# A change to a kernel

A Trainium2 kernel in raw Bass. Each change is traced through the code before it is run; then its result is given, and at the end why.

## The inputs

From the reference program:

~~~python
kernel_name = 'mk_cond_resid_d2_seqx_r8_6b4e1d'
~~~

The reference program's inputs, by name, type and shape:

~~~text
x: float32 [8, 128, 128]
cond_1024: float32 [8, 128]
L0_cond_gate_w: float32 [384, 4]
L0_cond_gate_b: float32 [4]
L0_cond_time_w: float32 [128, 8]
L0_cond_time_b: float32 [8]
L0_cond_ew1: float32 [4, 128, 512]
L0_cond_eb1: float32 [4, 512]
L0_cond_ew2: float32 [4, 512, 128]
L0_cond_eb2: float32 [4, 128]
L0_cond_sw1: float32 [128, 512]
L0_cond_sb1: float32 [512]
L0_cond_sw2: float32 [512, 128]
L0_cond_sb2: float32 [128]
L1_cond_base_up: float32 [128, 128]
L1_cond_base_down: float32 [128, 128]
L1_cond_ln_gamma: float32 [128]
L1_cond_ln_beta: float32 [128]
L1_cond_W1: float32 [128, 128]
L1_cond_bias1: float32 [128]
L1_cond_W2: float32 [128, 4096]
L1_cond_bias2: float32 [4096]
~~~

## The kernel

This version passes the check below.

~~~python
import math
from contextlib import ExitStack
import concourse.bass as bass
from concourse import mybir
ALU = mybir.AluOpType
ACT = mybir.ActivationFunctionType
AX = mybir.AxisListType
F32 = mybir.dt.float32
F32R = mybir.dt.float32r
EPS = 1e-5
def regions(T):
    third = T // 3
    rest = T - 2 * third
    return (0, 0, third), (2 * third, third, rest), (third, third + rest, third)
def moe_lowrank_kernel(nc, xT_d, w_d, cols_d, rows_d, base_d, W2_d, b2_d, out_d):
    D, B, T = xT_d.shape
    NE = w_d.shape[0]
    E = NE - 1
    SHARED = E
    NC = w_d.shape[2] // (2 * D)
    H = NC * 128
    R, QD = b2_d.shape
    Q = QD // D
    REGIONS = regions(T)
    HEAD, PROP = REGIONS[0][2], REGIONS[1][2]
    SPAN = {0: (0, T), 1: (0, HEAD + PROP), 2: (HEAD, T), 3: (0, T), SHARED: (0, T)}
    HALVES = 2
    HB = B // HALVES
    ORDER = (SHARED, 0, 3, 1, 2)
    CHUNKS = HALVES * NE * NC
    LAG = 3
    NZ, NH = 3, 5
    HALF_ROWS = HB * R
    STEP = 128 + HB
    def unit(i):
        u = i // NC
        return u // NE, ORDER[u % NE], i % NC, u
    with ExitStack() as ctx:
        def sb(name, shape, dt=F32):
            return ctx.enter_context(nc.sbuf_tensor(name, shape, dt))
        def pb(name):
            return ctx.enter_context(nc.psum_tensor(name, [128, 512], F32))
        def sem(name):
            return ctx.enter_context(nc.semaphore(name))
        xT = sb("xT", [128, B, T])
        w = sb("w", [128, NE, 2, H])
        cols = sb("cols", [128, cols_d.shape[1]])
        rows = sb("rows", [8, rows_d.shape[1]])
        base = sb("base", [128, 2, 128])
        W2 = sb("W2", [128, R, QD])
        b2 = sb("b2", [2 * HALF_ROWS, QD])
        EB1 = B
        EB2 = EB1 + NE * NC
        BIAS1 = EB2 + NE
        GAMMA, BETA = BIAS1 + 1, BIAS1 + 2
        GW = BETA + 1
        TW = GW + 3 * E
        OWN = TW + 2 * E
        condT = cols[:, 0:B]
        gw = cols[:, GW:TW].rearrange("p (k e) -> p k e", k=3)
        tw = cols[:, TW:OWN]
        own = cols[0:2 * HALF_ROWS, OWN:OWN + HB]
        W1 = cols[:, OWN + HB:OWN + HB + 128]
        cond = rows[:, 0:128]
        gate_b = rows[0:1, 128:128 + E]
        time_b = rows[0:1, 128 + E:128 + 3 * E]
        ident = rows[:, 128 + 3 * E:128 + 3 * E + 8]
        order_mask = rows[:, 136 + 3 * E:136 + 3 * E + 2 * E * E].rearrange("p (e t j) -> p e t j", e=E, t=2)
        down, upT = base[:, 0, :], base[:, 1, :]
        w_hi, w_lo = sb("w_hi", [128, NE, 2, H], F32R), sb("w_lo", [128, NE, 2, H], F32R)
        x_hi, x_lo = sb("x_hi", [128, B, T], F32R), sb("x_lo", [128, B, T], F32R)
        W2_hi, W2_lo = sb("W2_hi", [128, R, QD], F32R), sb("W2_lo", [128, R, QD], F32R)
        wide = sb("wide", [128, R * STEP], F32R)
        h = sb("h", [128, NH, 512])
        h_hi, h_lo = sb("h_hi", [128, NH, 512], F32R), sb("h_lo", [128, NH, 512], F32R)
        acc = sb("acc", [128, B, T])
        mid = sb("mid", [128, B, T])
        oT = sb("oT", [128, B, T])
        ones = sb("ones", [8, 128])
        table_probe = sb("table_probe", [1, 1])
        sums = sb("sums", [128, 3, B])
        joint = sb("joint", [128, 3, B])
        pooled = sb("pooled", [128, 3, B])
        sil = sb("sil", [128, 4, B])
        mod_s = sb("mod_s", [8, 2 * E])
        lg = sb("lg", [8, 7, E])
        sc = sb("sc", [8, 6])
        cmp = sb("cmp", [8, E, 2, E])
        cmpm = sb("cmpm", [8, E, 2, E])
        wdiag = sb("wdiag", [8, B, E])
        wbc = sb("wbc", [128, B, E])
        br = sb("br", [128, 5, B])
        powers = sb("powers", [128, 1 + B + E])
        stats = sb("stats", [8, 6])
        mv = sb("mv", [8, 4])
        cn = sb("cn", [8, 128])
        cT = sb("cT", [128, B])
        hc = sb("hc", [128, B])
        part = sb("part", [2 * HALF_ROWS, QD])
        lr = sb("lr", [2 * HALF_ROWS, Q, D])
        spread = sb("spread", [2 * HALF_ROWS, 2, HB, D])
        WM = sb("WM", [128, B, 128])
        WO = sb("WO", [128, B, 128])
        half_neg, inv_e, base_e = powers[0:8, 0:1], powers[:, 1:1 + B], powers[0:8, 1 + B:1 + B + E]
        Z = [pb(f"Z{i}") for i in range(NZ)]
        Y = [pb(f"Y{i}") for i in range(2)]
        S = [pb(f"S{i}") for i in range(3)]
        x_in = [sem(f"x_in{i}") for i in range(HALVES)]
        w_in = [sem(f"w_in{k}") for k in range(2 * NE)]
        cols_in = sem("cols_in")
        rows_in = sem("rows_in")
        base_in = sem("base_in")
        W2_in = [sem(f"W2_in{c}") for c in range(2)]
        b2_in = sem("b2_in")
        out_done = sem("out_done")
        consts_ok = sem("consts_ok")
        rstd_ok = sem("rstd_ok")
        w_lo_pool = sem("w_lo_pool")
        W2_lo_ok = sem("W2_lo_ok")
        spread_ok = sem("spread_ok")
        cnT_ok = sem("cnT_ok")
        hpre_ok = sem("hpre_ok")
        logit_ok = sem("logit_ok")
        wbc_ok = sem("wbc_ok")
        adapt_ok = sem("adapt_ok")
        merge_ok = sem("merge_ok")
        z_ok = sem("z_ok")
        y_ok = sem("y_ok")
        mid_ok = sem("mid_ok")
        o_ok = sem("o_ok")
        exp_sil = sem("exp_sil")
        probed = sem("probed")
        x0_hi = sem("x0_hi")
        hc_ok = sem("hc_ok")
        exp_ok = sem("exp_ok")
        h_ok = sem("h_ok")
        hi_ok = sem("hi_ok")
        last_hi = sem("last_hi")
        midg_ok = sem("midg_ok")
        ln_step = sem("ln_step")
        cn_ok = sem("cn_ok")
        cT_ok = sem("cT_ok")
        x1_hi = sem("x1_hi")
        x1_lo = sem("x1_lo")
        x_lo_ok = sem("x_lo_ok")
        w_hi_ok = sem("w_hi_ok")
        w_hi_act = sem("w_hi_act")
        w_lo_ok = sem("w_lo_ok")
        W2_hi_ok = sem("W2_hi_ok")
        pool_step = sem("pool_step")
        sil_step = sem("sil_step")
        gate_step = sem("gate_step")
        nmax_ok = sem("nmax_ok")
        shifted_ok = sem("shifted_ok")
        logits_read = sem("logits_read")
        wdiag_ok = sem("wdiag_ok")
        wbc_copied = sem("wbc_copied")
        br_step = sem("br_step")
        xb_ok = sem("xb_ok")
        wide_ok = sem("wide_ok")
        part_ok = sem("part_ok")
        lr_ok = sem("lr_ok")
        merged = sem("merged")
        lo_ok = sem("lo_ok")
        acc_ok = sem("acc_ok")
        acc_early = sem("acc_early")
        o_copied = sem("o_copied")
        ACT_HI = (0, 1, 5, 7, 9)
        DVE_LO = 1
        def w_part(tile, k):
            return tile[:, ORDER[k // 2], k % 2, :]
        def wait_hi(eng, k):
            if k in ACT_HI:
                eng.wait_ge(w_hi_act, ACT_HI.index(k) + 1)
            else:
                eng.wait_ge(w_hi_ok, k - sum(j < k for j in ACT_HI) + 1)
        def wait_split(eng, k):
            if k < DVE_LO:
                eng.wait_ge(w_lo_ok, k + 1)
            else:
                eng.wait_ge(w_lo_pool, k - DVE_LO + 1)
        def half(hf):
            return slice(hf * HB, (hf + 1) * HB)
        PIECES = ((0, HB), (HB, HB + HB // 2), (HB + HB // 2, B))
        MID_BANK = (S[0], S[1], Z[0])
        OUT_BANK = (S[2], Z[1], Z[2])
        block = ctx.enter_context(nc.Block())
        @block.sync
        def _(sp):
            def load_w(k):
                e, f = ORDER[k // 2], k % 2
                sp.dma_start(w[:, e, f, :], w_d[e, :, f * H:(f + 1) * H]).then_inc(w_in[k], 16)
            sp.dma_start(rows[:], rows_d).then_inc(rows_in, 16)
            sp.dma_start(xT[:, half(0), :], xT_d[:, half(0), :]).then_inc(x_in[0], 16)
            load_w(0)
            sp.dma_start(cols[:], cols_d).then_inc(cols_in, 16)
            load_w(1)
            sp.dma_start(xT[:, half(1), :], xT_d[:, half(1), :]).then_inc(x_in[1], 16)
            for k in range(2, 2 * NE):
                load_w(k)
            for c in range(2):
                rs = slice(c * R // 2, (c + 1) * R // 2)
                sp.dma_start(W2[:, rs, :], W2_d[:, rs, :]).then_inc(W2_in[c], 16)
            sp.dma_start(base[:], base_d).then_inc(base_in, 16)
            for hf in range(HALVES):
                sp.dma_start(b2[hf * HALF_ROWS:(hf + 1) * HALF_ROWS, :],
                             b2_d.unsqueeze(1).broadcast_to([R, HB, QD])).then_inc(b2_in, 16)
            for n, (b0, b1) in enumerate(PIECES):
                sp.wait_ge(o_copied, n + 1)
                sp.dma_start(out_d[:, b0:b1, :], oT[:, b0:b1, :]).then_inc(out_done, 16)
            sp.wait_ge(out_done, 16 * len(PIECES))
        @block.gpsimd
        def _(pool):
            pool.memset(wide[:].bitcast(F32), 0.0).then_inc(consts_ok, 1)
            pool.memset(half_neg, -0.5).then_inc(consts_ok, 1)
            pool.memset(inv_e, math.exp(-1)).then_inc(consts_ok, 1)
            pool.memset(base_e, math.e).then_inc(consts_ok, 1)
            pool.memset(ones[:], 1.0).then_inc(consts_ok, 1)
            pool.wait_ge(ln_step, 3)
            pool.wait_ge(consts_ok, 4)
            pool.tensor_tensor(mv[:, 3:4], mv[:, 2:3], half_neg, ALU.pow).then_inc(rstd_ok, 1)
            pool.wait_ge(cols_in, 16)
            pool.tensor_tensor(sil[:, 0, :], inv_e, condT, ALU.pow).then_inc(exp_sil, 1)
            def weight_lo(k):
                wait_hi(pool, k)
                pool.tensor_tensor(w_part(w_lo, k), w_part(w, k), w_part(w_hi, k).bitcast(F32),
                                   ALU.subtract).then_inc(w_lo_pool, 1)
            def add_bias(hf, src):
                xs = half(hf)
                for g, (_, p0, n) in enumerate(REGIONS):
                    pool.tensor_tensor(acc[:, xs, p0:p0 + n], src[:, xs, p0:p0 + n],
                                       br[:, g, xs].unsqueeze(2).broadcast_to([128, HB, n]),
                                       ALU.add).then_inc(xb_ok, 1)
            for k in range(DVE_LO, 5):
                weight_lo(k)
            pool.wait_ge(shifted_ok, 1)
            pool.tensor_tensor(lg[:, 2, :], base_e, lg[:, 0, :], ALU.pow).then_inc(exp_ok, 1)
            for k in range(5, 2 * NE):
                weight_lo(k)
            pool.wait_ge(x1_hi, 1)
            pool.tensor_tensor(x_lo[:, half(1), :], xT[:, half(1), :], x_hi[:, half(1), :].bitcast(F32),
                               ALU.subtract).then_inc(x1_lo, 1)
            for r in range(R):
                pool.wait_ge(W2_hi_ok, r + 1)
                pool.tensor_tensor(W2_lo[:, r, :], W2[:, r, :], W2_hi[:, r, :].bitcast(F32),
                                   ALU.subtract).then_inc(W2_lo_ok, 1)
            pool.wait_ge(br_step, 5)
            add_bias(1, xT)
            pool.wait_ge(lr_ok, 1)
            for k, q in ((0, 3), (1, 0)):
                pool.tensor_tensor(spread[:, k], lr[:, q, :].unsqueeze(1).broadcast_to([2 * HALF_ROWS, HB, D]),
                                   own.unsqueeze(2).broadcast_to([2 * HALF_ROWS, HB, D]),
                                   ALU.mult).then_inc(spread_ok, 1)
            pool.wait_ge(acc_ok, NE)
            add_bias(0, acc)
        @block.scalar
        def _(act):
            def weight_hi(k):
                act.wait_ge(w_in[k], 16)
                nc.scalar.activation(w_part(w_hi, k), w_part(w, k), ACT.Copy).then_inc(w_hi_act, 1)
            act.wait_ge(consts_ok, 5)
            nc.scalar.activation(table_probe[:], ones[0:1, 0:1], ACT.Gelu).then_inc(probed, 1)
            act.wait_ge(x_in[0], 16)
            nc.scalar.activation(x_hi[:, half(0), :], xT[:, half(0), :], ACT.Copy).then_inc(x0_hi, 1)
            weight_hi(0)
            weight_hi(1)
            act.wait_ge(cols_in, 16)
            act.wait_ge(hpre_ok, 1)
            nc.scalar.activation(hc[:], S[2][:, 0:B], ACT.Gelu, bias=cols[:, BIAS1:BIAS1 + 1]).then_inc(hc_ok, 1)
            def gelu(i):
                _, e, c, _ = unit(i)
                lo, hi = SPAN[e]
                n = HB * (hi - lo)
                act.wait_ge(z_ok, i + 1)
                if i >= NH:
                    act.wait_ge(lo_ok, i - NH + 1)
                b = EB1 + e * NC + c
                nc.scalar.activation(h[:, i % NH, 0:n], Z[i % NZ][:, 0:n], ACT.Gelu_apprx_tanh,
                                     bias=cols[:, b:b + 1]).then_inc(h_ok, 1)
            def hidden_hi(i):
                _, e, _, _ = unit(i)
                lo, hi = SPAN[e]
                n = HB * (hi - lo)
                act.wait_ge(h_ok, i + 1)
                if i >= NH:
                    act.wait_ge(y_ok, i - NH + 1)
                nc.scalar.activation(h_hi[:, i % NH, 0:n], h[:, i % NH, 0:n], ACT.Copy).then_inc(hi_ok, 1)
            weight_at = {3: 5, 6: 7, 8: 9}
            gelu(0)
            hidden_hi(0)
            gelu(1)
            for i in range(2, CHUNKS - 1):
                gelu(i)
                hidden_hi(i - 1)
                if i in weight_at:
                    weight_hi(weight_at[i])
            hidden_hi(CHUNKS - 2)
            gelu(CHUNKS - 1)
            for n, (b0, b1) in enumerate(PIECES):
                act.wait_ge(mid_ok, n + 1)
                nc.scalar.activation(mid[:, b0:b1, :].rearrange("p b t -> p (b t)"),
                                     MID_BANK[n][:, 0:(b1 - b0) * T], ACT.Gelu).then_inc(midg_ok, 1)
        @block.tensor
        def _(pe):
            def warm_up(products):
                pe.wait_ge(consts_ok, 1)
                for _ in range(products):
                    pe.matmul(Y[0][:], wide[:, 0:128], wide[:, 0:512], start=True, stop=True)
            def cond_turned():
                pe.wait_ge(rows_in, 16)
                pe.wait_ge(cn_ok, 1)
                pe.transpose(S[1][:, 0:B], cn[:], ident).then_inc(cnT_ok, 1)
            def cond_hidden():
                pe.wait_ge(cols_in, 16)
                pe.wait_ge(cT_ok, 1)
                pe.matmul(S[2][:, 0:B], W1, cT[:], start=True, stop=True).then_inc(hpre_ok, 1)
            def z_product(i):
                hf, e, c, _ = unit(i)
                lo, hi = SPAN[e]
                n = hi - lo
                if c == 0 and i > 0:
                    wait_split(pe, 2 * ORDER.index(e))
                    pe.wait_ge((x_lo_ok, x1_lo)[hf], 1)
                if i >= NZ:
                    pe.wait_ge(h_ok, i - NZ + 1)
                o = Z[i % NZ][:, 0:HB * n].rearrange("p (b t) -> p b t", b=HB)
                xs = half(hf)
                ws = slice(c * 128, (c + 1) * 128)
                if i == 0:
                    pe.wait_ge(x0_hi, 1)
                    wait_hi(pe, 0)
                pe.matmul(o, w_hi[:, e, 0, ws], x_hi[:, xs, lo:hi], start=True, stop=False)
                if i == 0:
                    pe.wait_ge(x_lo_ok, 1)
                pe.matmul(o, w_hi[:, e, 0, ws], x_lo[:, xs, lo:hi], start=False, stop=False)
                if i == 0:
                    wait_split(pe, 0)
                pe.matmul(o, w_lo[:, e, 0, ws], x_hi[:, xs, lo:hi], start=False, stop=True).then_inc(z_ok, 1)
            def y_product(i):
                _, e, c, u = unit(i)
                lo, hi = SPAN[e]
                n = HB * (hi - lo)
                if c == 0:
                    wait_split(pe, 2 * ORDER.index(e) + 1)
                    if u >= 2:
                        pe.wait_ge(acc_ok, u - 1)
                pe.wait_ge(lo_ok, i + 1)
                o = Y[u % 2][:, 0:n]
                s = i % NH
                ws = slice(c * 128, (c + 1) * 128)
                pe.matmul(o, w_hi[:, e, 1, ws], h_hi[:, s, 0:n], start=(c == 0), stop=False)
                pe.matmul(o, w_lo[:, e, 1, ws], h_hi[:, s, 0:n], start=False, stop=False)
                pe.matmul(o, w_hi[:, e, 1, ws], h_lo[:, s, 0:n], start=False, stop=(c == NC - 1)).then_inc(y_ok, 1)
            def logits():
                pe.wait_ge(consts_ok, 5)
                pe.wait_ge(sil_step, 3)
                pe.matmul(S[0][0:8, 8:8 + 2 * E], sil[:, 3, :], tw, start=True, stop=False)
                pe.matmul(S[0][0:8, 8:8 + 2 * E], ones[0:1, 0:8], time_b, start=False, stop=True)
                pe.wait_ge(pool_step, 7)
                for k in range(3):
                    pe.matmul(S[0][0:8, 0:E], pooled[:, k, :], gw[:, k, :], start=(k == 0), stop=False)
                pe.matmul(S[0][0:8, 0:E], ones[0:1, 0:8], gate_b, start=False, stop=True).then_inc(logit_ok, 1)
            def spread_weights():
                pe.wait_ge(wdiag_ok, 1)
                pe.matmul(S[1][:, 0:B * E], ones[:], wdiag[:].rearrange("p b e -> p (b e)"),
                          start=True, stop=True).then_inc(wbc_ok, 1)
            def adaptive(r0, r1):
                pe.wait_ge(wide_ok, 2)
                pe.wait_ge(logits_read, 1)
                for r in range(r0, r1):
                    pe.wait_ge(W2_lo_ok, r + 1)
                    ws = wide[:, r * 128:(r + 1) * 128]
                    pe.matmul(S[0][:], ws, W2_hi[:, r, :], start=(r == 0), stop=False)
                    mm = pe.matmul(S[0][:], ws, W2_lo[:, r, :], start=False, stop=(r == R - 1))
                if r1 == R:
                    mm.then_inc(adapt_ok, 1)
            def merge(m):
                hf, kind = m % 2, m // 2
                rr = slice(hf * HALF_ROWS, (hf + 1) * HALF_ROWS)
                pe.wait_ge(spread_ok, kind + 1)
                if m == 0:
                    pe.wait_ge(wbc_copied, 1)
                elif m == 1:
                    pe.wait_ge(hc_ok, 1)
                else:
                    pe.wait_ge(merged, m - 1)
                pe.matmul(S[1 + m % 2][:], lr[rr, 2 - kind, :], spread[rr, kind].rearrange("p b n -> p (b n)"),
                          start=True, stop=True).then_inc(merge_ok, 1)
            def mid_product(n):
                b0, b1 = PIECES[n]
                if n == 0:
                    pe.wait_ge(xb_ok, 6)
                    pe.wait_ge(lr_ok, 1)
                    pe.wait_ge(merged, 2)
                elif n == 1:
                    pe.wait_ge(acc_early, 1)
                    pe.wait_ge(merged, 3)
                else:
                    pe.wait_ge(acc_ok, HALVES * NE)
                for b in range(b0, b1):
                    j = b - b0
                    mm = pe.matmul(MID_BANK[n][:, j * T:(j + 1) * T], WM[:, b, :], acc[:, b, :], start=True, stop=True)
                mm.then_inc(mid_ok, 1)
            def out_product(n):
                b0, b1 = PIECES[n]
                pe.wait_ge(midg_ok, n + 1)
                pe.wait_ge(merged, 4)
                for b in range(b0, b1):
                    j = b - b0
                    mm = pe.matmul(OUT_BANK[n][:, j * T:(j + 1) * T], WO[:, b, :], mid[:, b, :], start=True, stop=True)
                mm.then_inc(o_ok, 1)
            side = {4: [logits], 11: [spread_weights],
                    28: [lambda: merge(0)], 29: [lambda: merge(1)], 32: [lambda: merge(2)], 33: [lambda: merge(3)],
                    CHUNKS + 1: [lambda: mid_product(0)]}
            for r in range(R):
                side[15 + r] = [lambda r=r: adaptive(r, r + 1)]
            warm_up(6)
            cond_turned()
            warm_up(2)
            cond_hidden()
            for i in range(CHUNKS + LAG):
                if i < CHUNKS:
                    z_product(i)
                for job in side.get(i, []):
                    job()
                if i >= LAG:
                    y_product(i - LAG)
            out_product(0)
            mid_product(1)
            mid_product(2)
            out_product(1)
            out_product(2)
        @block.vector
        def _(dve):
            def weight_hi(k):
                dve.wait_ge(w_in[k], 16)
                nc.vector.tensor_copy(w_part(w_hi, k), w_part(w, k)).then_inc(w_hi_ok, 1)
            def weight_lo(k):
                wait_hi(dve, k)
                nc.vector.tensor_tensor(w_part(w_lo, k), w_part(w, k), w_part(w_hi, k).bitcast(F32),
                                        ALU.subtract).then_inc(w_lo_ok, 1)
            def x_lo_part(hf):
                xs = half(hf)
                dve.wait_ge(x0_hi, 1)
                nc.vector.tensor_tensor(x_lo[:, xs, :], xT[:, xs, :], x_hi[:, xs, :].bitcast(F32),
                                        ALU.subtract).then_inc(x_lo_ok, 1)
            def x1_hi_part():
                dve.wait_ge(x_in[1], 16)
                nc.vector.tensor_copy(x_hi[:, half(1), :], xT[:, half(1), :]).then_inc(x1_hi, 1)
            def adaptive_hi(r):
                dve.wait_ge(W2_in[r // (R // 2)], 16)
                nc.vector.tensor_copy(W2_hi[:, r, :], W2[:, r, :]).then_inc(W2_hi_ok, 1)
            def layer_norm():
                dve.wait_ge(rows_in, 16)
                nc.vector.bn_stats(stats[:], cond).then_inc(ln_step, 1)
                dve.wait_ge(ln_step, 1)
                nc.vector.bn_aggr(mv[:, 0:2], stats[:]).then_inc(ln_step, 1)
                dve.wait_ge(ln_step, 2)
                nc.vector.tensor_scalar(mv[:, 2:3], mv[:, 1:2], EPS, None, ALU.add).then_inc(ln_step, 1)
            def normed():
                dve.wait_ge(rstd_ok, 1)
                nc.vector.tensor_scalar(cn[:], cond, mv[:, 0:1], mv[:, 3:4], ALU.subtract, ALU.mult).then_inc(cn_ok, 1)
            def affine_cond():
                dve.wait_ge(cols_in, 16)
                dve.wait_ge(cnT_ok, 1)
                nc.vector.tensor_scalar(cT[:], S[1][:, 0:B], cols[:, GAMMA:GAMMA + 1], cols[:, BETA:BETA + 1],
                                        ALU.mult, ALU.add).then_inc(cT_ok, 1)
            def silu():
                dve.wait_ge(exp_sil, 1)
                nc.vector.tensor_scalar(sil[:, 1, :], sil[:, 0, :], 1.0, None, ALU.add).then_inc(sil_step, 1)
                dve.wait_ge(sil_step, 1)
                nc.vector.reciprocal(sil[:, 2, :], sil[:, 1, :]).then_inc(sil_step, 1)
                dve.wait_ge(sil_step, 2)
                nc.vector.tensor_tensor(sil[:, 3, :], sil[:, 2, :], condT, ALU.mult).then_inc(sil_step, 1)
            def sum_tokens():
                dve.wait_ge(x_in[0], 16)
                dve.wait_ge(x_in[1], 16)
                for g, (_, p0, n) in enumerate(REGIONS):
                    nc.vector.tensor_reduce(sums[:, g, :], xT[:, :, p0:p0 + n], AX.X, ALU.add).then_inc(pool_step, 1)
            def pool_tokens():
                dve.wait_ge(pool_step, 3)
                nc.vector.tensor_tensor(joint[:, 1:3, :], sums[:, 0:3:2, :],
                                        sums[:, 1, :].unsqueeze(1).broadcast_to([128, 2, B]),
                                        ALU.add).then_inc(pool_step, 1)
            def pool_all():
                dve.wait_ge(pool_step, 4)
                nc.vector.tensor_tensor(joint[:, 0, :], joint[:, 1, :], sums[:, 2, :], ALU.add).then_inc(pool_step, 1)
                nc.vector.tensor_scalar(pooled[:, 1:3, :], joint[:, 1:3, :], 1.0 / (HEAD + PROP), None,
                                        ALU.mult).then_inc(pool_step, 1)
            def pool_mean():
                dve.wait_ge(pool_step, 6)
                nc.vector.tensor_scalar(pooled[:, 0, :], joint[:, 0, :], 1.0 / T, None, ALU.mult).then_inc(pool_step, 1)
            def gate_scaled():
                dve.wait_ge(logit_ok, 1)
                nc.vector.tensor_copy(mod_s[:], S[0][0:8, 8:8 + 2 * E]).then_inc(gate_step, 1)
                dve.wait_ge(gate_step, 1)
                nc.vector.scalar_tensor_tensor(out=lg[:, 0, :], in0=mod_s[:, 0:E], scalar=1.0, in1=S[0][0:8, 0:E],
                                               op0=ALU.add, op1=ALU.mult).then_inc(logits_read, 1)
            def gate_shifted():
                dve.wait_ge(logits_read, 1)
                nc.vector.tensor_tensor(lg[:, 1, :], lg[:, 0, :], mod_s[:, E:2 * E], ALU.add).then_inc(gate_step, 1)
            def gate_max():
                dve.wait_ge(gate_step, 2)
                nc.vector.tensor_reduce(sc[:, 0:1], lg[:, 1, :], AX.X, ALU.max, negate=True).then_inc(nmax_ok, 1)
                dve.wait_ge(nmax_ok, 1)
                nc.vector.tensor_scalar(lg[:, 0, :], lg[:, 1, :], sc[:, 0:1], None, ALU.add).then_inc(shifted_ok, 1)
            def gate_exp_sum():
                dve.wait_ge(exp_ok, 1)
                nc.vector.tensor_reduce(sc[:, 1:2], lg[:, 2, :], AX.X, ALU.add).then_inc(gate_step, 1)
            def gate_softmax():
                dve.wait_ge(gate_step, 3)
                nc.vector.reciprocal(sc[:, 2:3], sc[:, 1:2]).then_inc(gate_step, 1)
                dve.wait_ge(gate_step, 4)
                nc.vector.tensor_scalar(lg[:, 3, :], lg[:, 2, :], sc[:, 2:3], None, ALU.mult).then_inc(gate_step, 1)
            def gate_compare():
                dve.wait_ge(gate_step, 5)
                p_j = lg[:, 3, :].unsqueeze(1).broadcast_to([8, E, E])
                p_e = lg[:, 3, :].unsqueeze(2).broadcast_to([8, E, E])
                nc.vector.tensor_tensor(cmp[:, :, 0, :], p_j, p_e, ALU.is_ge).then_inc(gate_step, 1)
                nc.vector.tensor_tensor(cmp[:, :, 1, :], p_j, p_e, ALU.is_gt).then_inc(gate_step, 1)
            def gate_order():
                dve.wait_ge(gate_step, 7)
                nc.vector.tensor_tensor(cmpm[:], cmp[:], order_mask, ALU.mult).then_inc(gate_step, 1)
            def gate_rank():
                dve.wait_ge(gate_step, 8)
                nc.vector.tensor_reduce(lg[:, 4, :], cmpm[:].rearrange("p e t j -> p e (t j)"), AX.X,
                                        ALU.add).then_inc(gate_step, 1)
            def gate_largest():
                dve.wait_ge(gate_step, 9)
                nc.vector.scalar_tensor_tensor(out=lg[:, 5, :], in0=lg[:, 4, :], scalar=1.5, in1=lg[:, 3, :],
                                               op0=ALU.is_lt, op1=ALU.mult,
                                               accum_out=sc[:, 3:4]).then_inc(gate_step, 1)
            def gate_norm():
                dve.wait_ge(gate_step, 10)
                nc.vector.tensor_scalar(sc[:, 4:5], sc[:, 3:4], 1e-8, None, ALU.add).then_inc(gate_step, 1)
            def gate_inverse():
                dve.wait_ge(gate_step, 11)
                nc.vector.reciprocal(sc[:, 5:6], sc[:, 4:5]).then_inc(gate_step, 1)
            def gate_weights():
                dve.wait_ge(gate_step, 12)
                nc.vector.tensor_scalar(lg[:, 6, :], lg[:, 5, :], sc[:, 5:6], None, ALU.mult).then_inc(gate_step, 1)
            def gate_blocks():
                dve.wait_ge(gate_step, 13)
                nc.vector.tensor_tensor(wdiag[:], lg[:, 6, :].unsqueeze(1).broadcast_to([8, B, E]),
                                        ident.unsqueeze(2).broadcast_to([8, B, E]), ALU.mult).then_inc(wdiag_ok, 1)
            def copy_weights():
                dve.wait_ge(wbc_ok, 1)
                nc.vector.tensor_copy(wbc[:].rearrange("p b e -> p (b e)"), S[1][:, 0:B * E]).then_inc(wbc_copied, 1)
            def region_bias():
                def weight(e):
                    return wbc[:, :, e]
                def bias(e):
                    return cols[:, EB2 + e:EB2 + e + 1]
                dve.wait_ge(wbc_copied, 1)
                nc.vector.tensor_scalar(br[:, 3, :], weight(0), bias(0), bias(SHARED), ALU.mult,
                                        ALU.add).then_inc(br_step, 1)
                dve.wait_ge(br_step, 1)
                nc.vector.scalar_tensor_tensor(out=br[:, 4, :], in0=weight(3), scalar=bias(3), in1=br[:, 3, :],
                                               op0=ALU.mult, op1=ALU.add).then_inc(br_step, 1)
                dve.wait_ge(br_step, 2)
                nc.vector.scalar_tensor_tensor(out=br[:, 0, :], in0=weight(1), scalar=bias(1), in1=br[:, 4, :],
                                               op0=ALU.mult, op1=ALU.add).then_inc(br_step, 1)
                nc.vector.scalar_tensor_tensor(out=br[:, 2, :], in0=weight(2), scalar=bias(2), in1=br[:, 4, :],
                                               op0=ALU.mult, op1=ALU.add).then_inc(br_step, 1)
                dve.wait_ge(br_step, 4)
                nc.vector.scalar_tensor_tensor(out=br[:, 1, :], in0=weight(2), scalar=bias(2), in1=br[:, 0, :],
                                               op0=ALU.mult, op1=ALU.add).then_inc(br_step, 1)
            def hidden_lo(i):
                _, e, _, _ = unit(i)
                lo, hi = SPAN[e]
                n = HB * (hi - lo)
                s = i % NH
                if i == CHUNKS - 1:
                    dve.wait_ge(h_ok, i + 1)
                    nc.vector.tensor_copy(h_hi[:, s, 0:n], h[:, s, 0:n]).then_inc(last_hi, 1)
                    dve.wait_ge(last_hi, 1)
                else:
                    dve.wait_ge(hi_ok, i + 1)
                if i >= NH:
                    dve.wait_ge(y_ok, i - NH + 1)
                nc.vector.tensor_tensor(h_lo[:, s, 0:n], h[:, s, 0:n], h_hi[:, s, 0:n].bitcast(F32),
                                        ALU.subtract).then_inc(lo_ok, 1)
            def accumulate(u, batches=range(HB)):
                hf, e = u // NE, ORDER[u % NE]
                lo, hi = SPAN[e]
                n = hi - lo
                dve.wait_ge(y_ok, NC * (u + 1))
                y = Y[u % 2]
                if e == SHARED:
                    src = xT
                    if hf == 1:
                        dve.wait_ge(xb_ok, 3)
                        src = acc
                    nc.vector.tensor_tensor(acc[:, half(hf), :].rearrange("p b t -> p (b t)"), y[:],
                                            src[:, half(hf), :].rearrange("p b t -> p (b t)"),
                                            ALU.add).then_inc(acc_ok, 1)
                    return
                dve.wait_ge(acc_ok, u)
                dve.wait_ge(wbc_copied, 1)
                for j in batches:
                    b = hf * HB + j
                    ins = nc.vector.scalar_tensor_tensor(
                        out=acc[:, b, lo:hi], in0=y[:, j * n:(j + 1) * n], scalar=wbc[:, b, e:e + 1],
                        in1=acc[:, b, lo:hi], op0=ALU.mult, op1=ALU.add)
                    if u == HALVES * NE - 1 and b == PIECES[1][1] - 1:
                        ins.then_inc(acc_early, 1)
                if j == HB - 1:
                    ins.then_inc(acc_ok, 1)
            def widen():
                dve.wait_ge(hc_ok, 1)
                dve.wait_ge(consts_ok, 1)
                v = wide[:].rearrange("p (r k) -> p r k", k=STEP)
                def place(part):
                    return v[:, :, 64 * part:64 * part + 64].rearrange("p r (h s) -> p r h s", h=HALVES)[:, :, :, 0:HB]
                src = hc[:].rearrange("p (h j) -> p h j", h=HALVES).unsqueeze(1).broadcast_to([128, R, HALVES, HB])
                nc.vector.tensor_copy(place(0), src).then_inc(wide_ok, 1)
                dve.wait_ge(wide_ok, 1)
                nc.vector.tensor_tensor(place(1), src, place(0).bitcast(F32), ALU.subtract).then_inc(wide_ok, 1)
            def adaptive_part():
                dve.wait_ge(adapt_ok, 1)
                dve.wait_ge(b2_in, 32)
                nc.vector.tensor_tensor(part[:], S[0][64:128, :], b2[:], ALU.add).then_inc(part_ok, 1)
            def adaptive_biased():
                dve.wait_ge(part_ok, 1)
                nc.vector.tensor_tensor(lr[:].rearrange("p q d -> p (q d)"), S[0][0:64, :], part[:],
                                        ALU.add).then_inc(lr_ok, 1)
            def merge_out(m):
                hf, kind = m % 2, m // 2
                dst, fixed = ((WM, down), (WO, upT))[kind]
                dve.wait_ge(base_in, 16)
                dve.wait_ge(merge_ok, m + 1)
                nc.vector.tensor_tensor(dst[:, half(hf), :], S[1 + m % 2][:].rearrange("p (b n) -> p b n", b=HB),
                                        fixed.unsqueeze(1).broadcast_to([128, HB, 128]), ALU.add).then_inc(merged, 1)
            def result(n):
                b0, b1 = PIECES[n]
                dve.wait_ge(o_ok, n + 1)
                nc.vector.scalar_tensor_tensor(
                    out=oT[:, b0:b1, :].rearrange("p b t -> p (b t)"),
                    in0=acc[:, b0:b1, :].rearrange("p b t -> p (b t)"), scalar=2.0,
                    in1=OUT_BANK[n][:, 0:(b1 - b0) * T], op0=ALU.mult, op1=ALU.add).then_inc(o_copied, 1)
            layer_norm()
            normed()
            x_lo_part(0)
            affine_cond()
            weight_lo(0)
            sum_tokens()
            weight_hi(2)
            pool_tokens()
            silu()
            side = {0: [lambda: weight_hi(3), pool_all], 1: [pool_mean, lambda: weight_hi(4)],
                    2: [gate_scaled, lambda: weight_hi(6), gate_shifted], 3: [gate_max, lambda: weight_hi(8)],
                    4: [gate_exp_sum, gate_softmax], 5: [gate_compare, gate_order, gate_rank],
                    6: [gate_largest, lambda: accumulate(0), gate_norm],
                    7: [gate_inverse, x1_hi_part, gate_weights, widen, gate_blocks], 10: [copy_weights],
                    20: [region_bias], 23: [adaptive_part], 24: [adaptive_biased],
                    28: [lambda: merge_out(0)], 29: [lambda: merge_out(1)],
                    32: [lambda: merge_out(2)], 33: [lambda: merge_out(3)]}
            for r, i in enumerate((9, 11, 12, 13, 14, 16, 16, 17)):
                side.setdefault(i, []).append(lambda r=r: adaptive_hi(r))
            for u in range(1, HALVES * NE - 1):
                i = NC * (u + 1) - 1 + LAG
                if u % NE == 0:
                    side.setdefault(i, []).append(lambda u=u: accumulate(u))
                elif u == HALVES * NE - 2:
                    side.setdefault(i + 1, []).append(lambda u=u: accumulate(u))
                else:
                    side.setdefault(i, []).append(lambda u=u: accumulate(u, range(HB // 2)))
                    side.setdefault(i + 1, []).insert(0, lambda u=u: accumulate(u, range(HB // 2, HB)))
            for i in range(CHUNKS):
                hidden_lo(i)
                for job in side.get(i, []):
                    job()
            accumulate(HALVES * NE - 1)
            for n in range(len(PIECES)):
                result(n)
def kernel(x, cond_1024, L0_cond_gate_w, L0_cond_gate_b, L0_cond_time_w, L0_cond_time_b, L0_cond_ew1, L0_cond_eb1,
           L0_cond_ew2, L0_cond_eb2, L0_cond_sw1, L0_cond_sb1, L0_cond_sw2, L0_cond_sb2, L1_cond_base_up,
           L1_cond_base_down, L1_cond_ln_gamma, L1_cond_ln_beta, L1_cond_W1, L1_cond_bias1, L1_cond_W2,
           L1_cond_bias2):
    import numpy as np
    import concourse.bacc as bacc
    from concourse import mybir as _mybir
    from concourse.bass_utils import run_bass_kernel_spmd
    x = np.asarray(x)
    B, T, D = x.shape
    E, _, H = L0_cond_ew1.shape
    Q = 4
    R = L1_cond_W2.shape[1] // (Q * D)
    f = x.dtype
    spans = [slice(t0, t0 + n) for t0, _, n in regions(T)]
    xT = np.transpose(x, (2, 0, 1))
    xT = np.concatenate([xT[:, :, s] for s in spans], axis=2)
    first = np.concatenate([L0_cond_ew1, np.asarray(L0_cond_sw1)[None]])
    second = np.concatenate([L0_cond_ew2, np.asarray(L0_cond_sw2)[None]])
    second = second.reshape(E + 1, H // 128, 128, D).transpose(0, 2, 1, 3).reshape(E + 1, 128, H * D // 128)
    w = np.concatenate([first, second], axis=2)
    eb1 = np.concatenate([L0_cond_eb1, np.asarray(L0_cond_sb1)[None]]).reshape(-1, 128).T
    eb2 = np.concatenate([L0_cond_eb2, np.asarray(L0_cond_sb2)[None]]).T
    three = np.stack([L1_cond_bias1, L1_cond_ln_gamma, L1_cond_ln_beta], axis=1)
    gw = np.asarray(L0_cond_gate_w).reshape(3, D, E).transpose(1, 0, 2).reshape(D, 3 * E)
    hb = B // 2
    own = np.zeros((128, hb), f)
    for p in range(2 * hb * R):
        own[p, p % hb] = 1
    cols = np.concatenate([np.asarray(cond_1024).T, eb1, eb2, three, gw, L0_cond_time_w, own, L1_cond_W1], axis=1)
    order = np.zeros((8, E, 2, E), f)
    for e in range(E):
        order[:, e, 0, :e] = 1
        order[:, e, 1, e + 1:] = 1
    biases = np.zeros((8, 3 * E), f)
    biases[0, :E] = L0_cond_gate_b
    biases[0, E:] = L0_cond_time_b
    rows = np.concatenate([cond_1024, biases, np.eye(8, dtype=f), order.reshape(8, -1)], axis=1)
    base = np.stack([L1_cond_base_down, np.asarray(L1_cond_base_up).T], axis=1)
    W2 = np.asarray(L1_cond_W2).reshape(128, Q * D, R).transpose(0, 2, 1)
    b2 = np.asarray(L1_cond_bias2).reshape(Q * D, R).T
    nc = bacc.Bacc("TRN2", target_bir_lowering=False, num_devices=1)
    arrays, args = {}, []
    for name, a in (("xT", xT), ("w", w), ("cols", cols), ("rows", rows), ("base", base), ("W2", W2), ("b2", b2)):
        arrays[f"in_{name}"] = np.ascontiguousarray(a)
        args.append(nc.dram_tensor(f"in_{name}", a.shape, _mybir.dt.from_np(a.dtype), kind="ExternalInput").ap())
    out = nc.dram_tensor("out_0", xT.shape, _mybir.dt.from_np(f), kind="ExternalOutput").ap()
    moe_lowrank_kernel(nc, *args, out)
    r = run_bass_kernel_spmd(nc, [arrays], core_ids=[0])
    oT = r.results[0]["out_0"]
    back = np.concatenate([oT[:, :, p0:p0 + n] for _, p0, n in sorted(regions(T))], axis=2)
    return np.ascontiguousarray(np.transpose(back, (1, 2, 0)))
~~~

## The check

Each version is built for the chip and then run in the instruction-level simulator with its race detector on. The run must end, and the outputs must be finite and agree with the reference within bounds. A version can fail by a data race, a semaphore race, a deadlock, NaN or inf, wrong values, a read of memory that it has not written, or a refusal by the build. The simulator fills memory that was never written with NaN and refuses most reads of bytes that still belong to an earlier tile. The race detector takes semaphore waits and drains, with what follows from them, as order. Queue order serves between TensorE's matmuls and transposes, except in the row-tile case below; on another engine it does not order a compute instruction's write after an earlier compute instruction's read, whatever the distance. It also counts as data races, when nothing orders them, two engines on one PSUM bank and 32-partition quadrant, reads included; two matmuls from different row tiles of one tiling mode into one bank and quadrant; and two Pool instructions in which different Q7 cores both read or both write the same 16 partitions, the cores being counted from each operand's start partition. A wait on an engine's compute instruction covers its earlier compute instructions. Most reads of SBUF or PSUM bytes last written under another tensor's name are refused, padding included.

## Change 1, to the kernel above

~~~diff
--- before.py
+++ after.py
@@ -48,7 +48,7 @@
         rows = sb("rows", [8, rows_d.shape[1]])
         base = sb("base", [128, 2, 128])
         W2 = sb("W2", [128, R, QD])
-        b2 = sb("b2", [2 * HALF_ROWS, QD])
+        b2 = sb("b2", [128, QD])
         EB1 = B
         EB2 = EB1 + NE * NC
         BIAS1 = EB2 + NE
@@ -59,8 +59,10 @@
         condT = cols[:, 0:B]
         gw = cols[:, GW:TW].rearrange("p (k e) -> p k e", k=3)
         tw = cols[:, TW:OWN]
-        own = cols[0:2 * HALF_ROWS, OWN:OWN + HB]
-        W1 = cols[:, OWN + HB:OWN + HB + 128]
+        own = cols[:, OWN:OWN + HB]
+        is_lo = cols[:, OWN + HB:OWN + HB + 1]
+        sign = cols[:, OWN + HB + 1:OWN + HB + 2]
+        W1 = cols[:, OWN + HB + 2:OWN + HB + 130]
         cond = rows[:, 0:128]
         gate_b = rows[0:1, 128:128 + E]
         time_b = rows[0:1, 128 + E:128 + 3 * E]
@@ -96,9 +98,14 @@
         cn = sb("cn", [8, 128])
         cT = sb("cT", [128, B])
         hc = sb("hc", [128, B])
-        part = sb("part", [2 * HALF_ROWS, QD])
-        lr = sb("lr", [2 * HALF_ROWS, Q, D])
-        spread = sb("spread", [2 * HALF_ROWS, 2, HB, D])
+        summand = sb("summand", [128, QD])
+        other = sb("other", [128, QD])
+        lr = sb("lr", [128, Q, D])
+        lr_hi = sb("lr_hi", [128, Q, D], F32R)
+        lr_lo = sb("lr_lo", [128, 2, D])
+        kept = sb("kept", [128, 2, D])
+        left = sb("left", [128, 2, D], F32R)
+        spread = sb("spread", [128, 2, 2, HB, D], F32R)
         WM = sb("WM", [128, B, 128])
         WO = sb("WO", [128, B, 128])
         half_neg, inv_e, base_e = powers[0:8, 0:1], powers[:, 1:1 + B], powers[0:8, 1 + B:1 + B + E]
@@ -112,8 +119,10 @@
         base_in = sem("base_in")
         W2_in = [sem(f"W2_in{c}") for c in range(2)]
         b2_in = sem("b2_in")
+        other_in = sem("other_in")
         out_done = sem("out_done")
         consts_ok = sem("consts_ok")
+        b2_zero = sem("b2_zero")
         rstd_ok = sem("rstd_ok")
         w_lo_pool = sem("w_lo_pool")
         W2_lo_ok = sem("W2_lo_ok")
@@ -158,14 +167,18 @@
         br_step = sem("br_step")
         xb_ok = sem("xb_ok")
         wide_ok = sem("wide_ok")
-        part_ok = sem("part_ok")
+        summand_ok = sem("summand_ok")
         lr_ok = sem("lr_ok")
+        lr_hi_ok = sem("lr_hi_ok")
+        lr_lo_ok = sem("lr_lo_ok")
+        kept_ok = sem("kept_ok")
+        left_ok = sem("left_ok")
         merged = sem("merged")
         lo_ok = sem("lo_ok")
         acc_ok = sem("acc_ok")
         acc_early = sem("acc_early")
         o_copied = sem("o_copied")
-        ACT_HI = (0, 1, 5, 7, 9)
+        ACT_HI = (0, 5, 7, 9)
         DVE_LO = 1
         def w_part(tile, k):
             return tile[:, ORDER[k // 2], k % 2, :]
@@ -192,8 +205,8 @@
                 sp.dma_start(w[:, e, f, :], w_d[e, :, f * H:(f + 1) * H]).then_inc(w_in[k], 16)
             sp.dma_start(rows[:], rows_d).then_inc(rows_in, 16)
             sp.dma_start(xT[:, half(0), :], xT_d[:, half(0), :]).then_inc(x_in[0], 16)
+            sp.dma_start(cols[:], cols_d).then_inc(cols_in, 16)
             load_w(0)
-            sp.dma_start(cols[:], cols_d).then_inc(cols_in, 16)
             load_w(1)
             sp.dma_start(xT[:, half(1), :], xT_d[:, half(1), :]).then_inc(x_in[1], 16)
             for k in range(2, 2 * NE):
@@ -202,9 +215,14 @@
                 rs = slice(c * R // 2, (c + 1) * R // 2)
                 sp.dma_start(W2[:, rs, :], W2_d[:, rs, :]).then_inc(W2_in[c], 16)
             sp.dma_start(base[:], base_d).then_inc(base_in, 16)
+            sp.wait_ge(b2_zero, 1)
             for hf in range(HALVES):
-                sp.dma_start(b2[hf * HALF_ROWS:(hf + 1) * HALF_ROWS, :],
+                sp.dma_start(b2[hf * 64:hf * 64 + HALF_ROWS, :],
                              b2_d.unsqueeze(1).broadcast_to([R, HB, QD])).then_inc(b2_in, 16)
+            sp.wait_ge(summand_ok, 1)
+            for p0 in range(0, 128, 32):
+                p1 = p0 + 32 if p0 % 64 == 0 else p0 - 32
+                sp.dma_start(other[p0:p0 + 32, :], summand[p1:p1 + 32, :]).then_inc(other_in, 16)
             for n, (b0, b1) in enumerate(PIECES):
                 sp.wait_ge(o_copied, n + 1)
                 sp.dma_start(out_d[:, b0:b1, :], oT[:, b0:b1, :]).then_inc(out_done, 16)
@@ -216,6 +234,7 @@
             pool.memset(inv_e, math.exp(-1)).then_inc(consts_ok, 1)
             pool.memset(base_e, math.e).then_inc(consts_ok, 1)
             pool.memset(ones[:], 1.0).then_inc(consts_ok, 1)
+            pool.memset(b2[:], 0.0).then_inc(b2_zero, 1)
             pool.wait_ge(ln_step, 3)
             pool.wait_ge(consts_ok, 4)
             pool.tensor_tensor(mv[:, 3:4], mv[:, 2:3], half_neg, ALU.pow).then_inc(rstd_ok, 1)
@@ -246,11 +265,16 @@
                                    ALU.subtract).then_inc(W2_lo_ok, 1)
             pool.wait_ge(br_step, 5)
             add_bias(1, xT)
-            pool.wait_ge(lr_ok, 1)
-            for k, q in ((0, 3), (1, 0)):
-                pool.tensor_tensor(spread[:, k], lr[:, q, :].unsqueeze(1).broadcast_to([2 * HALF_ROWS, HB, D]),
-                                   own.unsqueeze(2).broadcast_to([2 * HALF_ROWS, HB, D]),
-                                   ALU.mult).then_inc(spread_ok, 1)
+            pool.wait_ge(lr_hi_ok, 1)
+            for kind, q in ((0, 3), (1, 0)):
+                for part in range(2):
+                    src = lr_hi[:, q, :].bitcast(F32)
+                    if part == 1:
+                        pool.wait_ge(lr_lo_ok, 1)
+                        src = lr_lo[:, q // 3, :]
+                    pool.tensor_tensor(spread[:, kind, part], src.unsqueeze(1).broadcast_to([128, HB, D]),
+                                       own.unsqueeze(2).broadcast_to([128, HB, D]),
+                                       ALU.mult).then_inc(spread_ok, 1)
             pool.wait_ge(acc_ok, NE)
             add_bias(0, acc)
         @block.scalar
@@ -263,7 +287,6 @@
             act.wait_ge(x_in[0], 16)
             nc.scalar.activation(x_hi[:, half(0), :], xT[:, half(0), :], ACT.Copy).then_inc(x0_hi, 1)
             weight_hi(0)
-            weight_hi(1)
             act.wait_ge(cols_in, 16)
             act.wait_ge(hpre_ok, 1)
             nc.scalar.activation(hc[:], S[2][:, 0:B], ACT.Gelu, bias=cols[:, BIAS1:BIAS1 + 1]).then_inc(hc_ok, 1)
@@ -376,21 +399,24 @@
                     mm.then_inc(adapt_ok, 1)
             def merge(m):
                 hf, kind = m % 2, m // 2
-                rr = slice(hf * HALF_ROWS, (hf + 1) * HALF_ROWS)
-                pe.wait_ge(spread_ok, kind + 1)
+                rr = slice(hf * 64, hf * 64 + 2 * HALF_ROWS)
+                r0 = slice(hf * 64, hf * 64 + HALF_ROWS)
+                pe.wait_ge(left_ok, 1)
+                pe.wait_ge(spread_ok, 2 * (kind + 1))
                 if m == 0:
                     pe.wait_ge(wbc_copied, 1)
                 elif m == 1:
                     pe.wait_ge(hc_ok, 1)
                 else:
                     pe.wait_ge(merged, m - 1)
-                pe.matmul(S[1 + m % 2][:], lr[rr, 2 - kind, :], spread[rr, kind].rearrange("p b n -> p (b n)"),
-                          start=True, stop=True).then_inc(merge_ok, 1)
+                hi, lo = (spread[:, kind, part].rearrange("p b n -> p (b n)") for part in range(2))
+                pe.matmul(S[1 + m % 2][:], left[rr, 1 - kind, :], hi[rr], start=True, stop=False)
+                pe.matmul(S[1 + m % 2][:], left[r0, 1 - kind, :], lo[r0], start=False, stop=True).then_inc(merge_ok, 1)
             def mid_product(n):
                 b0, b1 = PIECES[n]
                 if n == 0:
                     pe.wait_ge(xb_ok, 6)
-                    pe.wait_ge(lr_ok, 1)
+                    pe.wait_ge(summand_ok, 1)
                     pe.wait_ge(merged, 2)
                 elif n == 1:
                     pe.wait_ge(acc_early, 1)
@@ -410,7 +436,7 @@
                     mm = pe.matmul(OUT_BANK[n][:, j * T:(j + 1) * T], WO[:, b, :], mid[:, b, :], start=True, stop=True)
                 mm.then_inc(o_ok, 1)
             side = {4: [logits], 11: [spread_weights],
-                    28: [lambda: merge(0)], 29: [lambda: merge(1)], 32: [lambda: merge(2)], 33: [lambda: merge(3)],
+                    33: [lambda: merge(0)], 34: [lambda: merge(1)], 37: [lambda: merge(2)], 38: [lambda: merge(3)],
                     CHUNKS + 1: [lambda: mid_product(0)]}
             for r in range(R):
                 side[15 + r] = [lambda r=r: adaptive(r, r + 1)]
@@ -465,9 +491,10 @@
                 dve.wait_ge(cnT_ok, 1)
                 nc.vector.tensor_scalar(cT[:], S[1][:, 0:B], cols[:, GAMMA:GAMMA + 1], cols[:, BETA:BETA + 1],
                                         ALU.mult, ALU.add).then_inc(cT_ok, 1)
-            def silu():
+            def silu_sum():
                 dve.wait_ge(exp_sil, 1)
                 nc.vector.tensor_scalar(sil[:, 1, :], sil[:, 0, :], 1.0, None, ALU.add).then_inc(sil_step, 1)
+            def silu():
                 dve.wait_ge(sil_step, 1)
                 nc.vector.reciprocal(sil[:, 2, :], sil[:, 1, :]).then_inc(sil_step, 1)
                 dve.wait_ge(sil_step, 2)
@@ -611,19 +638,32 @@
                 dve.wait_ge(consts_ok, 1)
                 v = wide[:].rearrange("p (r k) -> p r k", k=STEP)
                 def place(part):
-                    return v[:, :, 64 * part:64 * part + 64].rearrange("p r (h s) -> p r h s", h=HALVES)[:, :, :, 0:HB]
+                    return v[:, :, 0:128].rearrange("p r (h q s) -> p r h q s", h=HALVES, q=2)[:, :, :, part, 0:HB]
                 src = hc[:].rearrange("p (h j) -> p h j", h=HALVES).unsqueeze(1).broadcast_to([128, R, HALVES, HB])
                 nc.vector.tensor_copy(place(0), src).then_inc(wide_ok, 1)
                 dve.wait_ge(wide_ok, 1)
                 nc.vector.tensor_tensor(place(1), src, place(0).bitcast(F32), ALU.subtract).then_inc(wide_ok, 1)
-            def adaptive_part():
+            def adaptive_out():
                 dve.wait_ge(adapt_ok, 1)
                 dve.wait_ge(b2_in, 32)
-                nc.vector.tensor_tensor(part[:], S[0][64:128, :], b2[:], ALU.add).then_inc(part_ok, 1)
-            def adaptive_biased():
-                dve.wait_ge(part_ok, 1)
-                nc.vector.tensor_tensor(lr[:].rearrange("p q d -> p (q d)"), S[0][0:64, :], part[:],
+                dve.wait_ge(b2_zero, 1)
+                nc.vector.tensor_tensor(summand[:], S[0][:], b2[:], ALU.add).then_inc(summand_ok, 1)
+            def adaptive_sum():
+                dve.wait_ge(other_in, 64)
+                nc.vector.tensor_tensor(lr[:].rearrange("p q d -> p (q d)"), summand[:], other[:],
                                         ALU.add).then_inc(lr_ok, 1)
+            def adaptive_split():
+                dve.wait_ge(lr_ok, 1)
+                nc.vector.tensor_copy(lr_hi[:], lr[:]).then_inc(lr_hi_ok, 1)
+                nc.vector.tensor_scalar(kept[:], lr[:, 1:3, :], is_lo, None, ALU.mult).then_inc(kept_ok, 1)
+                dve.wait_ge(lr_hi_ok, 1)
+                nc.vector.tensor_tensor(lr_lo[:], lr[:, 0:4:3, :], lr_hi[:, 0:4:3, :].bitcast(F32),
+                                        ALU.subtract).then_inc(lr_lo_ok, 1)
+            def adaptive_left():
+                dve.wait_ge(lr_hi_ok, 1)
+                dve.wait_ge(kept_ok, 1)
+                nc.vector.scalar_tensor_tensor(out=left[:], in0=lr_hi[:, 1:3, :].bitcast(F32), scalar=sign,
+                                               in1=kept[:], op0=ALU.mult, op1=ALU.add).then_inc(left_ok, 1)
             def merge_out(m):
                 hf, kind = m % 2, m // 2
                 dst, fixed = ((WM, down), (WO, upT))[kind]
@@ -640,21 +680,21 @@
                     in1=OUT_BANK[n][:, 0:(b1 - b0) * T], op0=ALU.mult, op1=ALU.add).then_inc(o_copied, 1)
             layer_norm()
             normed()
+            affine_cond()
             x_lo_part(0)
-            affine_cond()
             weight_lo(0)
+            weight_hi(1)
             sum_tokens()
             weight_hi(2)
-            pool_tokens()
-            silu()
-            side = {0: [lambda: weight_hi(3), pool_all], 1: [pool_mean, lambda: weight_hi(4)],
+            side = {0: [silu_sum, lambda: weight_hi(3), silu, pool_tokens, pool_all], 1: [pool_mean, lambda: weight_hi(4)],
                     2: [gate_scaled, lambda: weight_hi(6), gate_shifted], 3: [gate_max, lambda: weight_hi(8)],
                     4: [gate_exp_sum, gate_softmax], 5: [gate_compare, gate_order, gate_rank],
                     6: [gate_largest, lambda: accumulate(0), gate_norm],
                     7: [gate_inverse, x1_hi_part, gate_weights, widen, gate_blocks], 10: [copy_weights],
-                    20: [region_bias], 23: [adaptive_part], 24: [adaptive_biased],
-                    28: [lambda: merge_out(0)], 29: [lambda: merge_out(1)],
-                    32: [lambda: merge_out(2)], 33: [lambda: merge_out(3)]}
+                    20: [region_bias], 23: [adaptive_out], 27: [adaptive_sum], 28: [adaptive_split],
+                    29: [adaptive_left],
+                    33: [lambda: merge_out(0)], 34: [lambda: merge_out(1)],
+                    36: [lambda: merge_out(2)], 37: [lambda: merge_out(3)]}
             for r, i in enumerate((9, 11, 12, 13, 14, 16, 16, 17)):
                 side.setdefault(i, []).append(lambda r=r: adaptive_hi(r))
             for u in range(1, HALVES * NE - 1):
@@ -700,9 +740,11 @@
     gw = np.asarray(L0_cond_gate_w).reshape(3, D, E).transpose(1, 0, 2).reshape(D, 3 * E)
     hb = B // 2
     own = np.zeros((128, hb), f)
-    for p in range(2 * hb * R):
+    part = np.zeros((128, 2), f)
+    for p in range(128):
         own[p, p % hb] = 1
-    cols = np.concatenate([np.asarray(cond_1024).T, eb1, eb2, three, gw, L0_cond_time_w, own, L1_cond_W1], axis=1)
+        part[p] = (1, -1) if p // 32 % 2 else (0, 1)
+    cols = np.concatenate([np.asarray(cond_1024).T, eb1, eb2, three, gw, L0_cond_time_w, own, part, L1_cond_W1], axis=1)
     order = np.zeros((8, E, 2, E), f)
     for e in range(E):
         order[:, e, 0, :e] = 1
~~~

### Trace

**Step 1, the diff in order.**
- `b2` grows to 128 partitions. `cols` gains `is_lo` and `sign` ahead of `W1`.
- `part` goes. `summand`, `other`, `lr_hi`, `lr_lo`, `kept` and `left` arrive. `lr` and `spread` cover 128 partitions, and `spread` gets a part axis and F32R.
- New semaphores are `other_in`, `b2_zero`, `summand_ok`, `lr_hi_ok`, `lr_lo_ok`, `kept_ok` and `left_ok`. `ACT_HI` loses 1.
- SP: `cols` loads before `w` piece 0. It waits on `b2_zero`, places b2 at rows 0 and 64, and issues four swap DMAs.
- Pool: memset of `b2`, and four `spread` products.
- ACT: `weight_hi(1)` is removed.
- PE: `merge` makes two matmuls, at slots 33, 34, 37 and 38. `mid_product(0)` waits on `summand_ok`.
- DVE: the order of the opening changes, `silu` is split, `place` is regrouped, and there are new adaptive jobs with merge_outs at 33, 34, 36 and 37.
- Host: `part` columns, and `own` filled on all rows.

**Step 2, sizes.** `accumulate` reads `y[:]` of 512 columns as HB·T, and the name says r8. With B=8, HB=4, T=128, R=8, HALF_ROWS=32 and QD=512. `accumulate(0)` at slot 6 agrees with NC=4, hence CHUNKS=40.

**Step 3, space.** The adaptive tiles were 2048+2048+4096 = 8192 B per partition. They are now 2048·4 (summand, other, lr, lr_hi) + 1024·3 + 8192 = 19456. The rest: xT 4096, w 20480, cols 760, rows 720, base 1024, W2 16384, b2 2048, w splits 40960, x splits 8192, W2 splits 32768, wide 4224, h tiles 30720, acc/mid/oT 12288, ones 512, WM/WO 8192, small tiles about 1956. The sum is about 204,780 B, roughly 8 KB under the limit of about 208 KiB.

**Step 4, host columns.** The host order is `own` (4), `part` (2), `W1` (128). The kernel reads `OWN+HB`, `OWN+HB+1` and `OWN+HB+2` onwards. They match.

**Step 5, hi semaphores.** DVE now issues pieces 1,2,3,4,6,8. `k - sum(j < k ...) + 1` gives 1,2,3,4,5,6. ACT issues 0,5,7,9 and `ACT_HI.index(k)+1` gives 1 to 4. Pool's `weight_lo(1)` waits `w_hi_ok` 1, which DVE raises before `sum_tokens`. `y_product(0)` waits `w_lo_pool` 1 at PE slot 3. Every count names its piece.

**Step 6, start-up cycle?** DVE now sits in `affine_cond` before `x_lo_part(0)`. It needs `cnT_ok`, from `cond_turned`, which needs only `rows_in` and `cn_ok`. PE then needs `cT_ok`, then `x0_hi`, `x_lo_ok` and `w_lo_ok`, none of which waits for a z product. `silu_sum` at slot 0 needs Pool's `exp_sil`, issued before any `weight_lo`. `logits` sits at PE slot 4 and needs `pool_step` 7 from DVE slot 1. That slot needs `hi_ok` 2, so z(2) only. No cycle here.

**Step 7, silu and pooling order.** `sil_step` still runs 1, 2, 3. `pool_tokens` waits for 3, `pool_all` for 4 and raises 5 and 6, `pool_mean` waits for 6. Each dependent read keeps its wait.

**Step 8, wide layout.** The value for h, part, r, j lies at r·132+64h+32·part+j. Matmul r reads from r·128, so the output row is 64h+32·part+4r+j. For r=0: 0–3; r=4: 16–19; r=7: 28–31, inside 32. Does block r−1 leak in? For r=7, block 6 contributes offsets 104–131, beyond its last content at 99, so zeros. The destination shape [128,8,2,4] equals that of `src`.

**Step 9, b2.** Pool zeroes it, `sp.wait_ge(b2_zero, 1)` orders the DMAs, rows 0–31 and 64–95 receive 4r+j, and DVE waits `b2_in` 32 (two DMAs, all increments). Rows 32–63 and 96–127 hold zeros, so the bias is counted once.

**Step 10, swap.** p0=0,32,64,96 take p1=32,0,96,64. All 128 rows of `other` are written. `adaptive_sum` waits for 64 = 4·16, the complete count; the Trainium skill's page "DMA: Bandwidth & Descriptors" says only the full increment means that the data has landed. SP's earlier `summand_ok` wait also orders DVE's own write of `summand` before its read. `lr` is the same full sum in both blocks.

**Step 11, split algebra.** Block 0 has (is_lo, sign)=(0,1), so left=lr_hi. Block 1 has (1,−1), so left=lr−lr_hi. The K=64 product gives hi·hi+lo·hi; the second, on `r0`, adds hi·lo. q indices: left `1-kind` gives q 2, then 1, as `2-kind` did; spread uses q 3, 0; `lr_lo[:, q // 3]` gives 1, 0 against `0:4:3`. The values agree with the old product to split precision.

**Step 12, DVE and Pool waits.** `kept` reads `lr` after `lr_ok`. `lr_lo` waits `lr_hi_ok`; `left` waits that and `kept_ok`. Pool waits `lr_hi_ok`, then `lr_lo_ok`; `own` follows its early `cols_in` wait. Pool operands all start at partition 0 in SBUF, so each core stays on its own rows. Two-input DVE operations also start in one quadrant. F32R outputs are read as F32 through `bitcast`, as with `w_hi`.

**Step 13, merge on PE.** Can the two matmuls conflict across row tiles? They start at the same row, 0 or 64, with K=64 then K=32. These are different tiling modes over overlapping rows, whereas the collision concerns different row tiles of one mode. The "PSUM" page requires start first, then accumulation: `start=True`, then `start=False`, same columns. `spread_ok` 2 and 4 cover both parts of each kind. Bank reuse: merge 2 waits `merged` 1, merge 3 waits 2, the DVE readers of S[1] and S[2].

**Step 14, late deadlock?** `merge_out(0)` at DVE 33 follows `hidden_lo(33)`, which needs z(34). PE reaches it after merge(0), whose inputs come from DVE 29 and Pool. `merge_out(2)` at DVE 36 precedes PE slot 37. PE needs there `h_ok` 35 and, before it, y(33) with `lo_ok` 34, both already available; merge(2) then needs `merged` 1. `merge_out(3)` at 37 needs merge(3) at PE 38: z(38) needs `h_ok` 36, y(34) needs `lo_ok` 35, and `merged` is 2. y(36) at 39 needs `acc_ok` 8, from DVE 35. The earlier DVE slot is harmless.

**Step 15, moved wait.** `mid_product(0)` overwrites S[0]. The only remaining reader is `adaptive_out`, closed by `summand_ok`. S[1] is closed by `merged` 3, and S[2] by `merged` 4.

**Step 16, weighing.** No place led to a failure. The riskiest access is the pair of matmuls of different K into one bank; the shared start row and `start=False` on the second close it. Next is the swap through DMA, closed by `dve.wait_ge(other_in, 64)`. The Trainium skill does not say more on F32R at K=64, which leaves a small doubt. The forecast is a pass.

Verdict before the run: it passes the check (chance of passing: 88 in 100).

### Result

The version passed the check.

## Why change 1 passed

A near version failed with a data race:

~~~text
RaceCondition: Serialization hazard (Pool instruction with Q7 core 2 writing SBUF partitions 32-47 then Pool instruction with Q7 core 0 writing SBUF partitions 32-47): the earlier instruction is Pool instruction #7 and engine Pool is only synchronized with Pool instructions through #4 when the current instruction issues; two Q7 cores both reading, or both writing, the same 16 SBUF partitions at the same time can corrupt data and hang the Pool engine (seen on trn2 hardware). Make the Pool engine wait for the earlier instruction's completion before it issues the current one.
Earlier instruction:
[cut]
~~~

From that version to this one:

~~~diff
--- before.py
+++ after.py
@@ -216,4 +216,5 @@
                 sp.dma_start(W2[:, rs, :], W2_d[:, rs, :]).then_inc(W2_in[c], 16)
             sp.dma_start(base[:], base_d).then_inc(base_in, 16)
+            sp.wait_ge(b2_zero, 1)
             for hf in range(HALVES):
                 sp.dma_start(b2[hf * 64:hf * 64 + HALF_ROWS, :],
@@ -234,6 +235,5 @@
             pool.memset(base_e, math.e).then_inc(consts_ok, 1)
             pool.memset(ones[:], 1.0).then_inc(consts_ok, 1)
-            for p0 in (32, 96):
-                pool.memset(b2[p0:p0 + 32, :], 0.0).then_inc(b2_zero, 1)
+            pool.memset(b2[:], 0.0).then_inc(b2_zero, 1)
             pool.wait_ge(ln_step, 3)
             pool.wait_ge(consts_ok, 4)
@@ -647,5 +647,5 @@
                 dve.wait_ge(adapt_ok, 1)
                 dve.wait_ge(b2_in, 32)
-                dve.wait_ge(b2_zero, 2)
+                dve.wait_ge(b2_zero, 1)
                 nc.vector.tensor_tensor(summand[:], S[0][:], b2[:], ALU.add).then_inc(summand_ok, 1)
             def adaptive_sum():
~~~

The change adds Pool work, and Pool's cores share partitions by operand start. The deciding rule comes from the message: two Q7 cores both writing the same 16 SBUF partitions, with no wait between the instructions, is a hazard, seen on trn2 hardware. The cores are counted from the operand's start partition.

The near version zeroed only the padding with `pool.memset(b2[p0:p0 + 32, :], 0.0)` for `p0` 32 and 96. At start 32, core 0 writes partitions 32-47. An earlier memset starting at 0 over 128 partitions uses core 2 there. The earlier instruction is likely `pool.memset(inv_e, math.exp(-1))`; its text is cut. The tensors differ, but the hazard is about partitions, and Pool is synchronized only through #4.

This version writes `pool.memset(b2[:], 0.0).then_inc(b2_zero, 1)`. Like every other Pool operand here it starts at partition 0, so each core keeps its own 16 partitions.

The full memset now covers rows 0-31 and 64-95, which the bias DMAs fill. `sp.wait_ge(b2_zero, 1)` orders it before them; without that wait the two writes would be unordered (not run). The count in `dve.wait_ge(b2_zero, 1)` falls from 2 because there is one memset.

The trace in hindsight. The forecast was right. Step 12 decided it: "Pool operands all start at partition 0 in SBUF, so each core stays on its own rows". It states the fact that the near version broke, though it does not single out the new memset. Step 9 closes the other half with `sp.wait_ge(b2_zero, 1)`. The recount gives the same 19456 bytes, the same piece counts in step 5, and the same slots in step 14. For step 3 the small tiles come to 1928 bytes, not about 1956, so the sum is 204,752 and still roughly 8 KB under the limit.

The pass settles, for the checker, the doubt on F32R matmuls at K=64 and the pair of different K into one bank. It settles neither for the chip.

To carry over. When a change adds a Pool instruction on part of the partitions, compare its start partition with earlier Pool instructions that have no wait between, even on other tensors. If it is widened to start at 0, check that DMAs into the newly covered rows wait for it.
